# A change to a kernel

A Trainium2 kernel in raw Bass for eight cores. Each change is traced through the code before it is run; then its result is given, and at the end why.

## The inputs

From the reference program:

~~~python
kernel_name = 'mk_hybrid_d2_jaxref_r8_1127d9'
~~~

The reference program's inputs, by name, type and shape, before any split over the cores:

~~~text
L0_attn_a_resid_pre: float32 [8, 256, 256]
L0_attn_a_Wq: float32 [2048, 256]
L0_attn_a_Wk: float32 [2048, 256]
L0_attn_a_Wv: float32 [2048, 256]
L0_attn_a_Wo: float32 [256, 2048]
L0_attn_b_attn_norm_w: float32 [256]
L0_attn_b_Wq: float32 [256, 256]
L0_attn_b_Wk: float32 [256, 256]
L0_attn_b_Wv: float32 [256, 256]
L0_attn_b_Wg: float32 [256, 256]
L0_attn_b_Wo: float32 [256, 256]
L0_attn_b_conv_wq: float32 [256, 4]
L0_attn_b_conv_wk: float32 [256, 4]
L0_attn_b_conv_wv: float32 [256, 4]
L0_attn_b_gnorm_w: float32 [32]
L0_attn_b_mlp_norm_w: float32 [256]
L0_attn_b_W_gate: float32 [256, 704]
L0_attn_b_W_down: float32 [352, 256]
L0_ffn_router_w: float32 [16, 256]
L0_ffn_w_gate: float32 [16, 256, 176]
L0_ffn_w_up: float32 [16, 256, 176]
L0_ffn_w_down: float32 [16, 176, 256]
L0_ffn_sh_gate: float32 [256, 704]
L0_ffn_sh_up: float32 [256, 704]
L0_ffn_sh_down: float32 [704, 256]
L0_ffn_sh_gate_w: float32 [256, 1]
L1_attn_a_Wq: float32 [2048, 256]
L1_attn_a_Wk: float32 [2048, 256]
L1_attn_a_Wv: float32 [2048, 256]
L1_attn_a_Wg: float32 [2048, 256]
L1_attn_a_Wo: float32 [256, 2048]
L1_attn_a_Ws1: float32 [16, 256]
L1_attn_a_Ws2: float32 [1024, 16]
L1_attn_a_bs2: float32 [1024]
L1_attn_a_g_norm_weight: float32 [128]
L1_attn_b_norm_w: float32 [256]
L1_attn_b_select_proj_w: float32 [256, 256]
L1_attn_b_select_proj_b: float32 [256]
L1_attn_b_select_gate: float32 [256]
L1_attn_b_x_proj_w: float32 [384, 256]
L1_attn_b_dt_proj_w: float32 [256, 128]
L1_attn_b_dt_proj_b: float32 [256]
L1_attn_b_A_log: float32 [256, 128]
L1_attn_b_D_param: float32 [256]
L1_attn_b_out_proj_w: float32 [256, 256]
L1_ffn_gate_w: float32 [8, 256]
L1_ffn_w1: float32 [8, 176, 256]
L1_ffn_w2: float32 [8, 256, 176]
L1_ffn_w3: float32 [8, 176, 256]
L1_ffn_sw1: float32 [352, 256]
L1_ffn_sw2: float32 [256, 352]
L1_ffn_sw3: float32 [352, 256]
~~~

## The kernel

This version passes the check below. Parts that the changes do not touch are left out, as marked.

~~~python
from contextlib import ExitStack
import numpy as np
import concourse.bass as bass
from concourse import mybir
F32 = mybir.dt.float32
BF16 = mybir.dt.bfloat16
F32R = mybir.dt.float32r
ALU = mybir.AluOpType
ACT = mybir.ActivationFunctionType
AX = mybir.AxisListType.X
P = 128
CORES = 8
S, D = 256, 256
KC = D // P
# ... lines 15 to 17 left out
class Chain:
    def __init__(self, eng, sem):
        self.eng, self.sem, self.k = eng, sem, 0
# ... lines 21 to 23 left out
    def wait(self, carrier=None):
        self.eng.wait_ge(self.sem, self.k)
        if carrier is not None:
            self.eng.memset(carrier, 0.0)
# ... lines 28 to 36 left out
class Loads:
# ... lines 38 to 61 left out
    def start(self, eng):
        for view, src, arrived in self.first:
            eng.dma_start(view, src).then_inc(arrived, 16)
class Shared:
    def __init__(self, nc, ctx, dram):
        self.nc, self.ctx, self.dram = nc, ctx, dram
        sb = lambda name, shape, dt=F32: ctx.enter_context(nc.sbuf_tensor(name, shape, dt))
        self.x = sb("x", [P, CT, D])
        self.xn = sb("xn", [P, CT, D])
        self.xT = sb("xT", [P, KC, S])
# ... lines 72 to 101 left out
    def wait_normed(self, eng):
        eng.wait_ge(self.normed, CT * self.norms)
def dve_layer_norm(nc, sh, dve, chain, x, x_taken, root_eps=None):
# ... lines 105 to 107 left out
    chain.wait(carrier=sh.scratch[:, :])
# ... lines 109 to 128 left out
def pe_residual(nc, sh, out):
    nc.tensor.matmul(out, sh.ident[:, :], sh.x[:, :, :], start=True, stop=False, skip_group_check=True)
# ... lines 131 to 135 left out
        last = nc.scalar.activation(x, out, ACT.Copy)
    last.then_inc(sh.x_taken, 1)
    sh.takes += 1
def pool_rstd(nc, sh, pool, roots=1):
# ... lines 140 to 142 left out
def pe_three(nc, bank, highs, lows, start, stop, **kw):
    nc.tensor.matmul(bank, highs[0], highs[1], start=start, stop=False, **kw)
    nc.tensor.matmul(bank, highs[0], lows[1], start=False, stop=False, **kw)
    return nc.tensor.matmul(bank, lows[0], highs[1], start=False, stop=stop, **kw)
def pool_low(nc, value, high, low):
    return nc.gpsimd.tensor_tensor(low, value, high.bitcast(F32), ALU.subtract)
def pe_features(nc, src, ident, banks, done):
    for kc in range(KC):
# ... lines 151 to 153 left out
def pe_normed_features(nc, sh, pe, banks, done, root=False):
# ... lines 155 to 157 left out
        for kc in range(KC):
# ... lines 159 to 161 left out
def pe_stay_busy(nc, sh, bank, products):
    source = sh.ident[:, :].rearrange("p (a t) -> p a t", a=1).broadcast_to([P, 4, P])
    for _ in range(products):
        nc.tensor.matmul(bank.rearrange(BANK4[len(bank.shape)], t=P), sh.ident[:, :], source, start=True, stop=True,
                         skip_group_check=True)
# ... lines 167 to 169 left out
    sh.ident_ready = sh.sem("ld_ident")
# ... lines 171 to 194 left out
def l0_attention_loads(sh):
    d, loads = sh.dram, Loads(sh.block_inputs)
    loads.keys, loads.keys_in = loads.constant(d["a0_keys"], [P, CAUSAL])
    loads.w, loads.w_in = loads.ring(d["a0_w"], A0_HEADS, A0_RING, 4 * D)
    return loads
def l0_attention_block(nc, sh, loads, following):
# ... lines 201 to 205 left out
    RING = A0_RING
    SPLIT = 6
    SLOPES = [2.0 ** (-8.0 * (h + 1) / H) for h in range(H)]
    s = lambda name: sh.sem(f"a0_{name}")
    w_in, keys = loads.w_in, loads.keys
# ... lines 211 to 216 left out
    with ExitStack() as ctx:
        sb = lambda name, shape, dt=F32: ctx.enter_context(nc.sbuf_tensor(f"a0_{name}", shape, dt))
        ps = lambda name, shape: ctx.enter_context(nc.psum_tensor(f"a0_{name}", shape, F32))
        w = loads.w.rearrange("p r (a m) -> p r a m", a=4)
        w_h, w_l = (sb(f"w_{n}", [P, SPLIT, 4, D], F32R) for n in "hl")
# ... lines 222 to 235 left out
        def _(sp):
            sh.wait_normed(sp)
            sh.clear_old(sp)
            for h in range(RING, H):
                sp.wait_ge(qk_low, h - RING + 1)
                sp.wait_ge(vo_low, h - RING + 1)
                sp.dma_start(loads.w[:, h % RING, :], d["a0_w"][h]).then_inc(w_in[h][0], 16)
            following.start(sp)
        @block.tensor
        def _(pe):
            def project_qk(h):
# ... lines 247 to 250 left out
                for a in range(2):
                    for kc in range(KC):
                        last = pe_three(nc, qkb[h % 2][:, a, :], (part(w_h, a, kc), x_h[:, kc, :]),
                                        (part(w_l, a, kc), x_l[:, kc, :]), kc == 0, kc == KC - 1)
                last.then_inc(qk_done, 1)
            def project_v(pair, j):
# ... lines 257 to 261 left out
                for kc in range(KC):
                    tokens = slice(j * P, (j + 1) * P)
                    last = pe_three(nc, vb[pair % 2][:, j, :].rearrange("p (a e) -> p a e", a=2),
                                    (x_h[:, kc, tokens], both(w_h, kc)), (x_l[:, kc, tokens], both(w_l, kc)),
                                    kc == 0, kc == KC - 1, skip_group_check=True)
                last.then_inc(v_done, 1)
            def scores(h):
# ... lines 269 to 272 left out
                for half, (c0, c1) in enumerate(QCOLS):
                    last = nc.tensor.matmul(score[h % 2][:, c0:c1], q[:, h % 2, half * P:(half + 1) * P],
                                            k[:, h % 2, 0:(half + 1) * P], start=True, stop=True, skip_group_check=True)
# ... lines 276 to 282 left out
            def values(h):
# ... lines 284 to 287 left out
                nc.tensor.matmul(zb[:, 0, :], v[:, h // 2 % 2, 0, h % 2, :], probsT[:, h % 2, 0:S], start=True, stop=False,
                                 skip_group_check=True)
                nc.tensor.matmul(zb[:, 0, P:S], v[:, h // 2 % 2, 1, h % 2, :], probsT[:, h % 2, S:CAUSAL], start=False, stop=True,
                                 skip_group_check=True).then_inc(z_done, 1)
            def output(h):
                pe.wait_ge(z_ready, h + 1)
                pe.wait_ge(vo_low, h + 1)
                for j in range(CT):
                    tokens = slice(j * P, (j + 1) * P)
                    last = pe_three(nc, out[:, j, :], (z_h[:, h % 2, tokens], w_h[:, h % SPLIT, 3, :]),
                                    (z_l[:, h % 2, tokens], w_l[:, h % SPLIT, 3, :]),
                                    False, h == H - 1, skip_group_check=True)
# ... lines 300 to 327 left out
        def _(act):
            def high_qk(h):
                act.wait_ge(*w_in[h])
                if h >= SPLIT:
                    act.wait_ge(qk_done, h - SPLIT + 1)
                nc.scalar.activation(w_h[:, h % SPLIT, 0:2, :], w[:, h % RING, 0:2, :], ACT.Copy).then_inc(qk_high, 1)
            def high_vo(h):
                if h >= SPLIT:
                    act.wait_ge(wo_done, h - SPLIT + 1)
                nc.scalar.activation(w_h[:, h % SPLIT, 2:4, :], w[:, h % RING, 2:4, :], ACT.Copy).then_inc(vo_high, 1)
# ... lines 338 to 386 left out
        def _(pool):
            def low_qk(h):
                pool.wait_ge(qk_high, h + 1)
                pool_low(nc, w[:, h % RING, 0:2, :], w_h[:, h % SPLIT, 0:2, :], w_l[:, h % SPLIT, 0:2, :]).then_inc(qk_low, 1)
# ... lines 391 to 409 left out
        def _(dve):
            chain = sh.chain
            def low_vo(h):
                dve.wait_ge(vo_high, h + 1)
                nc.vector.tensor_tensor(w_l[:, h % SPLIT, 2:4, :], w[:, h % RING, 2:4, :],
                                        w_h[:, h % SPLIT, 2:4, :].bitcast(F32), ALU.subtract).then_inc(vo_low, 1)
# ... lines 416 to 472 left out
def ffn_loads(sh, weights, router, sel, experts, n_tiles, shared, gated):
    loads = Loads(sh.ffn_inputs)
    loads.router, loads.router_in = loads.constant(router, [P, KC, experts + gated])
    loads.w, loads.w_in = loads.ring(weights, n_tiles, FFN_RING, 2 * KC * P + D)
    loads.onehot, loads.onehot_in = loads.constant(sel, [P, (n_tiles - shared) * P], BF16)
    return loads
def ffn_block(nc, sh, loads, following, table_next, root_eps, tag, weights, experts, top, n_tiles, shared, gated):
    E, T, SHARED = experts, n_tiles, shared
    R = E + gated
# ... lines 482 to 487 stand in the diff
    w, w_in, rt, onehot = loads.w, loads.w_in, loads.router, loads.onehot
    xT_banked, xT_even, xT_odd, x_high, x_low = s("xT_banked"), s("xT_even"), s("xT_odd"), s("x_high"), s("x_low")
    logits_done, shifted, exps_done, parts_ready = s("logits"), s("shifted"), s("exps"), s("parts")
    shares_banked, shares_ready, shared_added = s("shares_banked"), s("shares"), s("shared_added")
    w_high, w_low, half_done = s("w_high"), s("w_low"), s("half_done")
    gu_done, silu_done, act_done, bcast_done = s("gu_done"), s("silu_done"), s("act_done"), s("bcast_done")
    hidden_done, hidden_high, hidden_low = s("hidden_done"), s("hidden_high"), s("hidden_low")
    down_done, init, x_final = s("down_done"), s("init"), s("x_final")
    with ExitStack() as ctx:
        sb = lambda name, shape, dt=F32: ctx.enter_context(nc.sbuf_tensor(f"{tag}_{name}", shape, dt))
        ps = lambda name, shape, dt=F32: ctx.enter_context(nc.psum_tensor(f"{tag}_{name}", shape, dt))
        GU = 2 * KC * P
        w_h, w_l = sb("w_h", [P, SPLITS, GU + D], F32R), sb("w_l", [P, SPLITS, GU + D], F32R)
# ... lines 501 to 506 stand in the diff
        parts = sb("parts", [P, CT, P], BF16)
        shares = sb("shares", [P, S], BF16)
        gu = [ps(f"gu{i}", [P, 2, S]) for i in range(BANKS)]
        bcast = [ps(f"bcast{i}", [P, 2 * S]) for i in range(2)]
        out = [ps(f"out{j}", [P, D]) for j in range(CT)]
        routed = lambda i, n: bcast[1][:, 64 * i:64 * i + CT * n].rearrange("p (j r) -> p j r", j=CT)
        logits, exps, rest, share, left = routed(0, R), routed(1, R), routed(2, E + pad), routed(3, E), routed(4, E)
        total = bcast[1][:, 64 * 5:64 * 5 + CT]
        turned = bcast[0][:, 0:S // 2].bitcast(BF16)
# ... lines 516 to 524 stand in the diff
        def _(sp):
# ... lines 526 to 532 stand in the diff
                rows = sh.dram["out"].rearrange("(j p) d -> p j d", p=P)
                for j in range(CT):
                    sp.wait_ge(x_final, j + 1)
                    sp.dma_start(rows[:, j, :], sh.x[:, j, :]).then_inc(sh.out_done, 16)
        @block.tensor
# ... lines 538 to 568 stand in the diff
            pe_normed_features(nc, sh, pe, (gu[0][:, 0, :], gu[1][:, 0, :]), xT_banked)
            if not gated:
                for j in range(CT):
                    nc.tensor.matmul(out[j][:, :], sh.ident[:, :], sh.x[:, j, :], start=True, stop=False, skip_group_check=True)
            pe.wait_ge(xT_even, 1)
            pe.wait_ge(xT_odd, 1)
            pe.wait_ge(*loads.router_in)
            for j in range(CT):
                for kc in range(KC):
# ... lines 578 to 585 stand in the diff
                    gate_up(t + AHEAD)
                if t == SHARED - 1:
                    pe.wait_ge(shares_ready, 1)
                    pe.wait_ge(*loads.onehot_in)
                    broadcast(SHARED)
                    broadcast(SHARED + 1)
                if t >= SHARED and t + 2 < T:
                    broadcast(t + 2)
                project(t)
                if t == SHARED - 2:
# ... lines 596 to 599 left out
            pe_stay_busy(nc, sh, bcast[(T - SHARED) % 2][:, :], 3 if following.first else 0)
        @block.scalar
        def _(act):
            def high(t):
                act.wait_ge(*w_in[t])
                if t >= SPLITS:
                    act.wait_ge(down_done, t - SPLITS + 1)
                nc.scalar.activation(w_h[:, t % SPLITS, :], w[:, t % RING, :], ACT.Copy).then_inc(w_high, 1)
            def silu(t):
                act.wait_ge(gu_done, t + 1)
                if t >= BANKS:
                    act.wait_ge(hidden_done, t - BANKS + 1)
                nc.scalar.activation(act_g[:, t % BANKS, :], gu[t % BANKS][:, 0, :], ACT.Silu).then_inc(silu_done, 1)
            def high_hidden(t):
                act.wait_ge(hidden_done, t + 1)
                if t >= HIDDEN:
# ... lines 616 to 642 stand in the diff
                if t + AHEAD < T:
                    silu(t + AHEAD)
            if table_next:
                act_first_table(nc, sh)
            if following.first and not gated:
                act_finish(nc, sh, act, [(sh.x[:, j, :], out[j][:, :]) for j in range(CT)])
        @block.gpsimd
        def _(pool):
            nc.gpsimd.memset(parts[:, :, :], 0.0).then_inc(init, 1)
# ... lines 652 to 661 stand in the diff
        def _(dve):
            chain = sh.chain
            link = chain.link
            def wide(v, n):
                return v.rearrange("p (j a) -> p j a", a=1).broadcast_to([P, CT, n])
# ... lines 667 to 673 stand in the diff
                                            ALU.mult).then_inc(act_done, 1)
# ... lines 675 to 684 stand in the diff
                link(nc.vector.tensor_reduce(total[:, :], exps[:, :, 0:E], AX, ALU.add))
                link(nc.vector.reciprocal(inv[:, :], total[:, :]))
                link(nc.vector.tensor_tensor(probs[:, :, 0:E], exps[:, :, 0:E], wide(inv[:, :], E), ALU.mult),
                     carrier=sh.scratch[:, :])
                for j in range(CT):
                    chain.mark(nc.vector.max(best[:, j, :], probs[:, j, :]))
# ... lines 691 to 712 left out
            nc.vector.tensor_copy(sh.xT[:, 1, :], gu[1][:, 0, :]).then_inc(xT_odd, 1)
            for kc in range(KC):
                dve.wait_ge(x_high, kc + 1)
                nc.vector.tensor_tensor(x_l[:, kc, :], gu[kc][:, 0, :], x_h[:, kc, :].bitcast(F32), ALU.subtract).then_inc(x_low, 1)
# ... lines 717 to 719 left out
                link(nc.vector.tensor_scalar(logit[:, :, E], logits[:, :, E], -1.0, None, ALU.mult))
            nc.vector.tensor_tensor(logit[:, :, 0:E], logits[:, :, 0:E], wide(top1[:, :], E), ALU.subtract).then_inc(shifted, 1)
            dve.wait_ge(init, 2)
            dve.wait_ge(exps_done, 1)
            best_of()
# ... lines 725 to 736 stand in the diff
                if gated and t == SHARED - 1:
                    dve.wait_ge(down_done, SHARED)
                    for j in range(CT):
                        nc.vector.scalar_tensor_tensor(out=sh.x[:, j, :], in0=out[j][:, :], scalar=gate[:, j:j + 1],
                                                       in1=sh.x[:, j, :], op0=ALU.mult, op1=ALU.add).then_inc(shared_added, 1)
                if t + AHEAD < T:
                    activate(t + AHEAD)
                if t == SHARED - 2:
                    dve.wait_ge(shares_banked, 1)
                    nc.vector.tensor_copy(shares[:, :], turned).then_inc(shares_ready, 1)
                    weigh(SHARED)
            banked = ((half_done, 1), (down_done, T))
# ... lines 749 to 767 left out
def retention_loads(sh):
    d, loads = sh.dram, Loads(sh.block_inputs)
    c = loads.constant
    loads.cols, loads.cols_in = c(d["rt_cols"], [P, KC, 3 * RT_TAPS + 3])
# ... lines 772 to 779 left out
def retention_block(nc, sh, loads, following):
    H, DK, TAPS, EPS, MT = RT_HEADS, D // RT_HEADS, RT_TAPS, 1e-5, RT_MT
# ... lines 782 to 787 left out
    w_high, w_low = s("w_high"), s("w_low")
# ... lines 789 to 796 left out
    gate_done, act_ready, hidden_ready, down_done = s("gate_done"), s("act_ready"), s("hidden_ready"), s("down_done")
    with ExitStack() as ctx:
        sb = lambda name, shape, dt=F32: ctx.enter_context(nc.sbuf_tensor(f"rt_{name}", shape, dt))
        ps = lambda name: ctx.enter_context(nc.psum_tensor(f"rt_{name}", [P, 2, 2 * S], F32))
        wqkvg, wo, w_gate, w_down = loads.wqkvg, loads.wo, loads.w_gate, loads.w_down
        swap, rope, decay, cols = loads.swap, loads.rope, loads.decay, loads.cols
# ... lines 803 to 806 left out
        w_h, w_l = (sb(f"w_{n}", [P, 3, KC, D], F32R) for n in "hl")
# ... lines 808 to 821 left out
        act_g = sb("act_g", [P, MT, S])
# ... lines 823 to 825 left out
        both = lambda bank: bank[:, :, 0:S]
# ... lines 827 to 835 left out
        def _(pe):
# ... lines 837 to 840 left out
            for a, bank in enumerate((Bk, C, E)):
                pe.wait_ge(w_low, a + 1)
                for m in range(KC):
                    for kc in range(KC):
                        cols_m = slice(m * P, (m + 1) * P)
                        last = pe_three(nc, bank[:, m, 0:S], (w_h[:, a, kc, cols_m], x_h[:, kc, :]),
                                        (w_l[:, a, kc, cols_m], x_l[:, kc, :]), kc == 0, kc == KC - 1)
# ... lines 848 to 852 left out
            def convolve_v(j):
                pe.wait_ge(raw_ready, 3)
                for m in range(KC):
                    for i in range(TAPS):
                        last = nc.tensor.matmul(E[:, j, m * P:(m + 1) * P], raw[:, 2, m, j * P + i:(j + 1) * P + i],
                                                taps[:, m, i, :], start=i == 0, stop=i == TAPS - 1, skip_group_check=True)
# ... lines 859 to 863 left out
            def scores(m):
# ... lines 865 to 867 left out
                for kb in range(CT):
                    for i in range(HT):
                        rows = slice(DK * i, DK * (i + 1))
                        last = nc.tensor.matmul(score[i][:, kb * S:kb * S + S - kb * P], turned[rows, 1, m, kb * P:(kb + 1) * P],
                                                turned[rows, 0, m, kb * P:S], start=True, stop=True, skip_group_check=True)
                        if kb == CT - 1:
                            last.then_inc(a_done, 1)
            def values(m):
                pe.wait_ge(a_ready, HT * (m + 1))
                for kb in range(CT):
                    for i in range(HT):
                        h = HT * m + i
                        last = nc.tensor.matmul(E[DK * i:DK * (i + 1), m, kb * P:S], v[:, kb, h * DK:(h + 1) * DK],
                                                ad[:, i, (0, S)[kb]:(S, CAUSAL)[kb]], start=kb == 0, stop=kb == CT - 1,
                                                skip_group_check=True)
# ... lines 883 to 894 left out
            for j in range(CT):
                for kc in range(KC):
                    last = nc.tensor.matmul(A[:, j, 0:D], sh.xT[:, kc, j * P:(j + 1) * P], wqkvg[:, 3, kc, :],
# ... lines 898 to 915 left out
            for kc in range(KC):
                pe.wait_ge(turned_ready, kc + 1)
                for j in range(CT):
                    last = nc.tensor.matmul(A[:, j, 0:D], featT[:, kc, j * P:(j + 1) * P], wo_scaled[:, kc, :],
                                            start=kc == 0, stop=kc == KC - 1, skip_group_check=True)
# ... lines 921 to 935 left out
            for j in range(CT):
                nc.tensor.matmul(E[:, j, 0:D], sh.ident[:, :], sh.x[:, j, :], start=True, stop=False, skip_group_check=True)
                nc.tensor.matmul(E[:, j, 0:D], sh.ident[:, :], hh[:, j, :], start=False, stop=False, skip_group_check=True)
            for t in range(MT):
                pe.wait_ge(hidden_ready, t + 1)
                for j in range(CT):
                    last = nc.tensor.matmul(E[:, j, 0:D], act_g[:, t, j * P:(j + 1) * P], w_down[:, t, :],
                                            start=False, stop=t == MT - 1, skip_group_check=True)
            last.then_inc(down_done, 1)
            pe_stay_busy(nc, sh, A[:, 0, :], 3)
        @block.scalar
        def _(act):
# ... lines 948 to 952 left out
            for a in range(3):
                nc.scalar.activation(w_h[:, a, :, :], wqkvg[:, a, :, :], ACT.Copy).then_inc(w_high, 1)
            act.wait_ge(*loads.cols_in)
            act.wait_ge(init, 1)
            for kc in range(KC):
                act.wait_ge(xT_banked, kc + 1)
                nc.scalar.activation(x_h[:, kc, :], A[:, kc, 0:S], ACT.Copy, scale=cols[:, kc, 12:13]).then_inc(x_high, 1)
            for kc in range(KC):
                act.wait_ge(x_low, kc + 1)
                last = nc.scalar.activation(sh.xT[:, kc, :], A[:, kc, 0:S], ACT.Copy, scale=cols[:, kc, 12:13])
# ... lines 963 to 987 left out
            for kc in range(KC):
                last = nc.scalar.activation(featT[:, kc, :], Bk[:, kc, 0:S], ACT.Copy, scale=cols[:, kc, 13:14])
            last.then_inc(turned_ready, 1)
            for t, bank in enumerate((A, Bk, C)):
                act.wait_ge(gate_done, t + 1)
                nc.scalar.activation(act_g[:, t, :], bank[:, 0, 0:S], ACT.Silu).then_inc(act_ready, 1)
# ... lines 994 to 996 left out
        def _(pool):
# ... lines 998 to 1002 left out
            for a in range(3):
                pool.wait_ge(w_high, a + 1)
                pool_low(nc, wqkvg[:, a, :, :], w_h[:, a, :, :], w_l[:, a, :, :]).then_inc(w_low, 1)
            pool.wait_ge(*loads.cols_in)
            for m in range(KC):
                for i in range(TAPS):
                    last = nc.gpsimd.tensor_scalar(taps[:, m, i, :], sh.ident[:, :], cols[:, m, 2 * TAPS + i:2 * TAPS + i + 1],
# ... lines 1010 to 1012 left out
            for kc in range(KC):
                last = nc.gpsimd.tensor_scalar(wo_scaled[:, kc, :], wo[:, kc, :], cols[:, kc, 14:15], 1.0, ALU.mult, ALU.mult)
# ... lines 1015 to 1026 left out
        def _(dve):
# ... lines 1028 to 1036 left out
            for kc in range(KC):
                dve.wait_ge(x_high, kc + 1)
                nc.vector.scalar_tensor_tensor(out=x_l[:, kc, :], in0=A[:, kc, 0:S], scalar=cols[:, kc, 12:13],
                                               in1=x_h[:, kc, :].bitcast(F32), op0=ALU.mult,
                                               op1=ALU.subtract).then_inc(x_low, 1)
            for a in range(2):
                dve.wait_ge(raw_ready, a + 1)
                for i in range(TAPS):
                    for m in range(KC):
                        tap = cols[:, m, a * TAPS + i:a * TAPS + i + 1]
# ... lines 1047 to 1094 left out
            for t, bank in enumerate((A, Bk, C)):
                dve.wait_ge(act_ready, t + 1)
                nc.vector.tensor_tensor(act_g[:, t, :], act_g[:, t, :], bank[:, 1, 0:S], ALU.mult).then_inc(hidden_ready, 1)
            dve.wait_ge(down_done, 1)
            dve_layer_norm(nc, sh, dve, chain, both(E), True)
A1_HEADS, A1_RING, A1_SLOTS, A1_LOW = 16, 6, 64, 16
def l1_attention_loads(sh):
# ... lines 1102 to 1105 left out
    loads.w, loads.w_in = loads.ring(d["a1_w"], A1_HEADS, A1_RING, 5 * D)
# ... lines 1107 to 1109 left out
def l1_attention_block(nc, sh, loads, following):
# ... lines 1111 to 1113 left out
    RA = R + 1
    RING = A1_RING
    SPLIT = 3
    WV, WO, W_END = 2 * D, 4 * D, 5 * D
# ... lines 1118 to 1120 left out
    w_in = loads.w_in
    xT_banked, x_high, xT_ready, x_low = s("xT_banked"), s("x_high"), s("xT_ready"), s("x_low")
    w_high, w_low = s("w_high"), s("w_low")
# ... lines 1124 to 1137 left out
    with ExitStack() as ctx:
        sb = lambda name, shape, dt=F32: ctx.enter_context(nc.sbuf_tensor(f"a1_{name}", shape, dt))
        ps = lambda name: ctx.enter_context(nc.psum_tensor(f"a1_{name}_bank", [P, 2 * S], F32))
        w, ws1, ws2, rope, masks, gn = loads.w, loads.ws1, loads.ws2, loads.rope, loads.masks, loads.gn
        w_h, w_l = (sb(f"w_{n}", [P, SPLIT, WO], F32R) for n in "hl")
# ... lines 1143 to 1146 left out
        low = sb("low", [RA, S])
# ... lines 1148 to 1176 left out
        def _(sp):
            sh.wait_normed(sp)
            sh.clear_old(sp)
            for h in range(RING, H):
                sp.wait_ge(wo_low, h - RING + 1)
                sp.dma_start(w[:, h % RING, :], d["a1_w"][h]).then_inc(w_in[h][0], 16)
            following.start(sp)
        @block.tensor
        def _(pe):
            def project_qk(h):
                pe.wait_ge(w_low, 2 * h + 1)
                if h:
                    pe.wait_ge(qk_swapped, h)
                for a_ in range(2):
                    for kc in range(KC):
                        cols = slice(a_ * D + kc * P, a_ * D + (kc + 1) * P)
                        last = pe_three(nc, pair[:, a_, :], (w_h[:, h % SPLIT, cols], x_h[:, kc, :]),
                                        (w_l[:, h % SPLIT, cols], x_l[:, kc, :]), kc == 0, kc == KC - 1)
                last.then_inc(qk_done, 1)
            def project_vg(h, j):
                pe.wait_ge(w_low, 2 * h + 2)
# ... lines 1198 to 1201 left out
                for kc in range(KC):
                    last = pe_three(nc, vg[:, j, :, :], (x_h[:, kc, tokens], both(w_h, kc)),
                                    (x_l[:, kc, tokens], both(w_l, kc)), kc == 0, kc == KC - 1,
                                    skip_group_check=True)
                if j == CT - 1:
                    last.then_inc(vg_done, 1)
            def slots(group, t):
                if group:
                    pe.wait_ge(ok_read, t + 1)
                for j in range(CT):
                    last = nc.tensor.matmul(slotb[:, j, :], low[:, j * P:(j + 1) * P],
                                            ws2[:, group * GROUP * M:(group + 1) * GROUP * M],
                                            start=True, stop=True, skip_group_check=True)
                last.then_inc(slot_done, 1)
            def slot_sums(h):
# ... lines 1217 to 1221 left out
                nc.tensor.matmul(sumb, masks[:, 1, 0:P], es(h), start=True, stop=False, skip_group_check=True)
                nc.tensor.matmul(sumb[:, 1, :], ones[:, :], es(h)[:, 0, :], start=False, stop=True,
                                 skip_group_check=True).then_inc(sum_done, 1)
# ... lines 1225 to 1228 left out
            def causal_products(bank, keys, queries):
                for kb in range(CT):
                    last = nc.tensor.matmul(bank[:, kb * S:kb * S + S - kb * P], keys[:, kb * P:(kb + 1) * P],
                                            queries[:, kb * P:S], start=True, stop=True, skip_group_check=True)
# ... lines 1233 to 1241 left out
            def ok_products(h):
# ... lines 1243 to 1245 left out
                for half in range(CT):
                    for kb in range(half + 1):
                        last = nc.tensor.matmul(okb[:, half, :], key_block(a, half, kb), es(h)[:, kb, :],
                                                start=kb == 0, stop=kb == half, skip_group_check=True)
# ... lines 1250 to 1260 left out
            def o_products(h):
# ... lines 1262 to 1265 left out
                for half in range(CT):
                    for kb in range(half + 1):
                        last = nc.tensor.matmul(o_bank[:, half * DH:(half + 1) * DH], key_block(w2, half, kb),
                                                v[:, h % 2, kb, :], start=kb == 0, stop=kb == half, skip_group_check=True)
# ... lines 1270 to 1277 left out
            def output(h):
                pe.wait_ge(oT_ready, h + 1)
                pe.wait_ge(wo_low, h + 1)
                for j in range(CT):
                    tokens = slice(j * P, (j + 1) * P)
                    last = pe_three(nc, out[:, j, :], (oT_h[:, tokens], wo_h[:, h % SPLIT, :]),
                                    (oT_l[:, tokens], wo_l[:, h % SPLIT, :]),
                                    False, h == H - 1, skip_group_check=True)
# ... lines 1286 to 1292 left out
            for kc in range(KC):
                last = nc.tensor.matmul(o_bank[0:R, 0:S], ws1[:, kc, :], sh.xT[:, kc, :], start=kc == 0, stop=kc == KC - 1)
# ... lines 1295 to 1339 left out
        def _(act):
# ... lines 1341 to 1362 left out
            def high(h, part):
                cols = slice(part * WV, (part + 1) * WV)
                act.wait_ge(*w_in[h])
                if h >= SPLIT:
                    act.wait_ge(vg_done, h - SPLIT + 1)
                nc.scalar.activation(w_h[:, h % SPLIT, cols], w[:, h % RING, cols], ACT.Copy).then_inc(w_high, 1)
# ... lines 1369 to 1387 left out
            def high_wo(h):
                if h >= SPLIT:
                    act.wait_ge(wo_done, h - SPLIT + 1)
                nc.scalar.activation(wo_h[:, h % SPLIT, :], w[:, h % RING, WO:W_END], ACT.Copy).then_inc(wo_high, 1)
            act.wait_ge(sh.var_ready, sh.norms)
            high(0, 0)
# ... lines 1394 to 1396 left out
            for kc, bank in enumerate((qk_bank, vg_bank)):
                act.wait_ge(x_low, kc + 1)
                nc.scalar.activation(sh.xT[:, kc, :], bank[:, 0:S], ACT.Copy).then_inc(xT_ready, 1)
            high(0, 1)
            high(1, 0)
            act.wait_ge(init, 3)
            act.wait_ge(low_done, 1)
            nc.scalar.activation(low[0:R, :], o_bank[0:R, 0:S], ACT.Copy).then_inc(low_ready, 1)
            swap_qk(0)
            high(1, 1)
            high(2, 0)
            high(2, 1)
# ... lines 1409 to 1413 left out
            for t in range(H + 2):
# ... lines 1415 to 1418 left out
                if t + 3 < H:
                    high(t + 3, 0)
                    high(t + 3, 1)
# ... lines 1422 to 1439 left out
        def _(pool):
            nc.gpsimd.memset(low[:, :], 1.0).then_inc(init, 1)
# ... lines 1442 to 1452 left out
            def low_w(h, part):
                cols = slice(part * WV, (part + 1) * WV)
                pool.wait_ge(w_high, 2 * h + part + 1)
                pool_low(nc, w[:, h % RING, cols], w_h[:, h % SPLIT, cols], w_l[:, h % SPLIT, cols]).then_inc(w_low, 1)
            def low_wo(h):
                pool.wait_ge(wo_high, h + 1)
                pool_low(nc, w[:, h % RING, WO:W_END], wo_h[:, h % SPLIT, :], wo_l[:, h % SPLIT, :]).then_inc(wo_low, 1)
# ... lines 1460 to 1580 left out
def ssm_loads(sh):
    d, loads = sh.dram, Loads(sh.block_inputs)
    c = loads.constant
    loads.cols, loads.cols_in = c(d["ss_cols"], [P, KC, 5])
# ... lines 1585 to 1592 left out
def ssm_block(nc, sh, loads, following):
# ... lines 1594 to 1596 left out
    DEEP, SLOTS, BANKS, CROWS = 4, 2, 2, 6
# ... lines 1598 to 1600 left out
    products = lambda k: sum(j <= k for j in direct)
# ... lines 1602 to 1621 left out
    with ExitStack() as ctx:
        sb = lambda name, shape, dt=F32: ctx.enter_context(nc.sbuf_tensor(f"ss_{name}", shape, dt))
        ps = lambda name: ctx.enter_context(nc.psum_tensor(f"ss_{name}", [P, 2, S], F32))
        w_sel, w_delta, w_bc, w_dt, w_out = loads.w_sel, loads.w_delta, loads.w_bc, loads.w_dt, loads.w_out
        onehot, cols, a_log = loads.onehot, loads.cols, loads.a_log
# ... lines 1627 to 1630 left out
        z, e, w1, low, dt, u = (sb(n, [P, KC, S]) for n in ("z", "e", "w1", "low", "dt", "u"))
# ... lines 1632 to 1640 left out
        b_rows, spare, y = [ps(f"b_rows{i}") for i in range(BANKS)], ps("spare"), ps("y")
# ... lines 1642 to 1663 left out
        def _(pe):
# ... lines 1665 to 1668 left out
            for m in range(KC):
                for kc in range(KC):
                    last = nc.tensor.matmul(selected[:, m, :], w_sel[:, kc, m * P:(m + 1) * P], sh.xT[:, kc, :],
                                            start=kc == 0, stop=kc == KC - 1, skip_group_check=True)
            last.then_inc(select_done, 1)
            pe_stay_busy(nc, sh, spare[:, :, :], 2)
            def project_rows(unit):
                bank, bc, g0 = UNITS[unit]
                for g in range(2):
                    for kc in range(KC):
                        last = nc.tensor.matmul(bank[0:ROWS, g, :], w_bc[:, kc, bc * G + g0 + g, :], xg[:, kc, :],
                                                start=kc == 0, stop=kc == KC - 1, skip_group_check=True)
# ... lines 1681 to 1688 left out
            for m in range(KC):
                last = nc.tensor.matmul(step[:, m, :], w_dt[:, m * P:(m + 1) * P], delta[:, :], start=True, stop=True,
                                        skip_group_check=True)
# ... lines 1692 to 1698 left out
            for half in range(CT):
                for kc in range(KC):
                    last = nc.tensor.matmul(b_turned[:, half, :].rearrange("p (g r) -> p g r", g=G),
                                            xg[:, kc, half * P:(half + 1) * P], w_bc[:, kc, 0:G, 0:RN],
                                            start=kc == 0, stop=kc == KC - 1, skip_group_check=True)
# ... lines 1704 to 1725 left out
            def spread_b(n):
# ... lines 1727 to 1730 left out
                if n >= BANKS:
                    pe.wait_ge(dbu_ready, n - BANKS + 1)
                for i in range(2):
                    g, r = divmod(2 * k + i, RN)
                    last = nc.tensor.matmul(b_rows[n % BANKS][:, i, :], onehot[:, r, :], packed[:, g, :],
                                            start=True, stop=True, skip_group_check=True)
                last.then_inc(b_spread, 1)
            def add(k):
# ... lines 1739 to 1741 left out
                for i in range(2):
                    if k == PAIRS - 1:
                        pe.wait_ge(last_hc, i + 1)
                    for m in range(KC):
                        last = nc.tensor.matmul(y[:, m, :], sh.ident[:, :], hc[:, k % DEEP, i, m, :],
                                                start=k == 0 and i == 0 and m == 0, stop=k == PAIRS - 1 and i == 1,
                                                skip_group_check=True)
# ... lines 1749 to 1751 left out
            for k in range(PAIRS):
                if k + 1 in direct:
                    spread_b(direct.index(k + 1))
# ... lines 1755 to 1761 left out
            for j in range(CT):
                nc.tensor.matmul(b_rows[j][:, 0, :], sh.ident[:, :], sh.x[:, j, :], start=True, stop=False, skip_group_check=True)
            add(PAIRS - 1)
            pe.wait_ge(*loads.w_out_in)
            for kc in range(KC):
                pe.wait_ge(y_ready, kc + 1)
                for j in range(CT):
                    last = nc.tensor.matmul(b_rows[j][:, 0, :], yT[:, kc, j * P:(j + 1) * P], w_out[:, kc, :],
                                            start=False, stop=kc == KC - 1, skip_group_check=True)
# ... lines 1771 to 1774 left out
        def _(act):
# ... lines 1776 to 1780 left out
            for kc in range(KC):
                last = nc.scalar.activation(sh.xT[:, kc, :], x_turned[:, kc, 0, :], ACT.Copy, scale=cols[:, kc, 0:1])
            last.then_inc(xT_ready, 1)
            act.wait_ge(select_done, 1)
            for m in range(KC):
                last = nc.scalar.activation(mask[:, m, :], selected[:, m, :], ACT.Sigmoid, scale=cols[:, m, 2:3],
# ... lines 1787 to 1791 left out
            def high(b):
                bank, _, g0 = UNITS[2 * b]
                act.wait_ge(bc_done, 2 * b + 1)
                nc.scalar.activation(packed[:, g0:g0 + 2, :], bank[0:ROWS, :, :], ACT.Copy).then_inc(high_ready, 1)
# ... lines 1796 to 1810 left out
            high(0)
            act.wait_ge(dt_sum, 1)
            nc.scalar.activation(flat(low[:, :, :]), flat(w1[:, :, :]), ACT.Ln).then_inc(dt_ln, 1)
# ... lines 1814 to 1843 left out
            for k in range(PAIRS):
# ... lines 1845 to 1852 left out
                if k == 0:
                    high(1)
# ... lines 1855 to 1873 left out
        def _(dve):
# ... lines 1875 to 1877 left out
            nc.vector.tensor_tensor(gated_bias[:, :], cols[:, :, 1], cols[:, :, 2], ALU.mult).then_inc(bias_ready, 1)
# ... lines 1879 to 1884 left out
            nc.vector.tensor_tensor(flat(xg[:, :, :]), flat(mask[:, :, :]), flat(sh.xT[:, :, :]), ALU.mult).then_inc(xg_ready, 1)
# ... lines 1886 to 1897 left out
            for m in range(KC):
                nc.vector.tensor_scalar(z[:, m, :], step[:, m, :], cols[:, m, 3:4], None, ALU.add).then_inc(dt_in, 1)
# ... lines 1900 to 2042 left out
def pack_ffn(gates, ups, downs):
    def whole(a, axis):
        short = -a.shape[axis] % P
        return np.pad(a, [(0, short if ax == axis else 0) for ax in range(2)])
# ... lines 2047 to 2076 left out
        sh = Shared(nc, ctx, d)
# ... lines 2078 to 2112 left out
~~~

## The check

Each version is built for the chip and then run in the instruction-level simulator with its race detector on. The run must end, and the outputs must be finite and agree with the reference within bounds. A version can fail by a data race, a semaphore race, a deadlock, NaN or inf, wrong values, a read of memory that it has not written, or a refusal by the build. The simulator fills memory that was never written with NaN and refuses most reads of bytes that still belong to an earlier tile.

## Change 1, to the kernel above

~~~diff
--- before.py
+++ after.py
@@ -482,6 +482,7 @@
     AHEAD = 4
     BANKS, RING, SPLITS = 4, FFN_RING, 7
     HIDDEN = 4
+    WHOLE_IN, WHOLE_HIDDEN = (0,), (0, T - 2, T - 1)
     pad = max(8 - top, 4)
     assert 3 * E <= P
     s = lambda name: sh.sem(f"{tag}_{name}")
@@ -501,6 +502,7 @@
         x_h, x_l = sb("x_h", [P, KC, S], F32R), sb("x_l", [P, KC, S], F32R)
         act_g = sb("act_g", [P, BANKS, S])
         hidden_h, hidden_l = sb("hidden_h", [P, HIDDEN, S], F32R), sb("hidden_l", [P, HIDDEN, S], F32R)
+        hidden_w = sb("hidden_w", [P, len(WHOLE_HIDDEN), S])
         logit = sb("logit", [P, CT, R])
         top1, inv, gate = sb("top1", [P, CT]), sb("inv", [P, CT]), sb("gate", [P, CT])
         probs, best = sb("probs", [P, CT, E + pad]), sb("best", [P, CT, 8])
@@ -516,9 +518,20 @@
         def hidden(t):
             return gu[t % BANKS][:, 1, :] if t < SHARED else bcast[(t - SHARED) % 2][:, 0:S]
         block = sh.block
+        def whole(t):
+            return hidden_w[:, WHOLE_HIDDEN.index(t), :]
+        def split_weights(t):
+            return t + 1 - sum(u <= t for u in WHOLE_IN)
+        def split_hiddens(t):
+            return t + 1 - sum(u <= t for u in WHOLE_HIDDEN)
+        def wait_hidden(eng, t):
+            if t in WHOLE_HIDDEN:
+                eng.wait_ge(hidden_done, t + 1)
+            else:
+                eng.wait_ge(hidden_low, split_hiddens(t))
         def wait_freed(eng, t):
             if t < SHARED:
-                eng.wait_ge(hidden_low, t + 1)
+                wait_hidden(eng, t)
             else:
                 eng.wait_ge(act_done, t - SHARED + 1)
         @block.sync
@@ -526,7 +539,10 @@
             sh.wait_normed(sp)
             sh.clear_old(sp)
             for t in range(RING, T):
-                sp.wait_ge(w_low, t - RING + 1)
+                if t - RING in WHOLE_IN:
+                    sp.wait_ge(down_done, t - RING + 1)
+                else:
+                    sp.wait_ge(w_low, split_weights(t - RING))
                 sp.dma_start(w[:, t % RING, :], weights[t]).then_inc(w_in[t][0], 16)
             following.start(sp)
             if not following.first:
@@ -538,31 +554,42 @@
         def _(pe):
             def gate_up(t):
                 i, slot = t % BANKS, t % SPLITS
-                pe.wait_ge(w_low, t + 1)
+                if t in WHOLE_IN:
+                    pe.wait_ge(*w_in[t])
+                else:
+                    pe.wait_ge(w_low, split_weights(t))
                 if t >= BANKS:
                     wait_freed(pe, t - BANKS)
                 for a in range(2):
                     for kc in range(KC):
                         cols = slice((a * KC + kc) * P, (a * KC + kc + 1) * P)
+                        if t in WHOLE_IN:
+                            last = nc.tensor.matmul(gu[i][:, a, :], w[:, t % RING, cols], sh.xT[:, kc, :],
+                                                    start=kc == 0, stop=kc == KC - 1)
+                            continue
                         last = pe_three(nc, gu[i][:, a, :], (w_h[:, slot, cols], x_h[:, kc, :]),
                                         (w_l[:, slot, cols], x_l[:, kc, :]), kc == 0, kc == KC - 1)
                 last.then_inc(gu_done, 1)
             def broadcast(t):
                 k = t - SHARED
                 if k >= 2:
-                    pe.wait_ge(hidden_low, t - 1)
+                    wait_hidden(pe, t - 2)
                 nc.tensor.matmul(bcast[k % 2][:, 0:S], onehot[:, k * P:(k + 1) * P], shares[:, :],
                                  start=True, stop=True).then_inc(bcast_done, 1)
             def project(t):
-                pe.wait_ge(hidden_low, t + 1)
+                wait_hidden(pe, t)
                 if gated and t == SHARED:
                     pe.wait_ge(shared_added, CT)
                 starts, ends = (0, SHARED) if gated else (), (SHARED - 1, T - 1) if gated else (T - 1,)
                 for j in range(CT):
                     cols = slice(j * P, (j + 1) * P)
-                    last = pe_three(nc, out[j][:, :], (hidden_h[:, t % HIDDEN, cols], w_h[:, t % SPLITS, GU:GU + D]),
-                                    (hidden_l[:, t % HIDDEN, cols], w_l[:, t % SPLITS, GU:GU + D]),
-                                    t in starts, t in ends, skip_group_check=True)
+                    if t in WHOLE_HIDDEN:
+                        last = nc.tensor.matmul(out[j][:, :], whole(t)[:, cols], w[:, t % RING, GU:GU + D],
+                                                start=t in starts, stop=t in ends, skip_group_check=True)
+                    else:
+                        last = pe_three(nc, out[j][:, :], (hidden_h[:, t % HIDDEN, cols], w_h[:, t % SPLITS, GU:GU + D]),
+                                        (hidden_l[:, t % HIDDEN, cols], w_l[:, t % SPLITS, GU:GU + D]),
+                                        t in starts, t in ends, skip_group_check=True)
                     if t == T - 1 and j == 0:
                         last.then_inc(half_done, 1)
                 last.then_inc(down_done, 1)
@@ -578,8 +605,9 @@
                     last = nc.tensor.matmul(logits[:, j, :], sh.xT[:, kc, j * P:(j + 1) * P], rt[:, kc, :],
                                             start=kc == 0, stop=kc == KC - 1, skip_group_check=True)
             last.then_inc(logits_done, 1)
+            gate_up(0)
             pe.wait_ge(x_low, KC)
-            for t in range(AHEAD):
+            for t in range(1, AHEAD):
                 gate_up(t)
             for t in range(T):
                 if t + AHEAD < T:
@@ -616,27 +644,25 @@
                     act.wait_ge(down_done, t - HIDDEN + 1)
                 nc.scalar.activation(hidden_h[:, t % HIDDEN, :], hidden(t), ACT.Copy).then_inc(hidden_high, 1)
             act.wait_ge(sh.var_ready, sh.norms)
-            high(0)
+            high(1)
             act.wait_ge(xT_banked, 1)
             nc.scalar.activation(sh.xT[:, 0, :], gu[0][:, 0, :], ACT.Copy).then_inc(xT_even, 1)
             nc.scalar.activation(x_h[:, 0, :], gu[0][:, 0, :], ACT.Copy).then_inc(x_high, 1)
             act.wait_ge(xT_odd, 1)
             nc.scalar.activation(x_h[:, 1, :], gu[1][:, 0, :], ACT.Copy).then_inc(x_high, 1)
-            high(1)
             high(2)
+            high(3)
             act.wait_ge(shifted, 1)
             nc.scalar.activation(exps[:, :, :], logit[:, :, :], ACT.Exp).then_inc(exps_done, 1)
-            high(3)
             high(4)
             silu(0)
             high(5)
             silu(1)
-            high_hidden(0)
             silu(2)
             high_hidden(1)
             silu(3)
             for t in range(T):
-                if t and t + 1 < T:
+                if t and t + 1 < T and t + 1 not in WHOLE_HIDDEN:
                     high_hidden(t + 1)
                 if t + 6 < T:
                     high(t + 6)
@@ -652,10 +678,11 @@
             nc.gpsimd.memset(probs[:, :, :], -1.0).then_inc(init, 1)
             def low(t):
                 slot = t % SPLITS
-                pool.wait_ge(w_high, t + 1)
+                pool.wait_ge(w_high, split_weights(t))
                 pool_low(nc, w[:, t % RING, :], w_h[:, slot, :], w_l[:, slot, :]).then_inc(w_low, 1)
             for t in range(T):
-                low(t)
+                if t not in WHOLE_IN:
+                    low(t)
             if following.first:
                 pool_rstd(nc, sh, pool, 1 if root_eps is None else 2)
         @block.vector
@@ -667,7 +694,7 @@
             def activate(t):
                 dve.wait_ge(silu_done, t + 1)
                 if t < SHARED:
-                    nc.vector.tensor_tensor(hidden(t), act_g[:, t % BANKS, :], gu[t % BANKS][:, 1, :],
+                    nc.vector.tensor_tensor(whole(t) if t in WHOLE_HIDDEN else hidden(t), act_g[:, t % BANKS, :], gu[t % BANKS][:, 1, :],
                                             ALU.mult).then_inc(hidden_done, 1)
                 else:
                     nc.vector.tensor_tensor(act_g[:, t % BANKS, :], act_g[:, t % BANKS, :], gu[t % BANKS][:, 1, :],
@@ -675,10 +702,10 @@
             def weigh(t):
                 dve.wait_ge(bcast_done, t - SHARED + 1)
                 dve.wait_ge(act_done, t - SHARED + 1)
-                nc.vector.tensor_tensor(hidden(t), act_g[:, t % BANKS, :], bcast[(t - SHARED) % 2][:, 0:S],
+                nc.vector.tensor_tensor(whole(t) if t in WHOLE_HIDDEN else hidden(t), act_g[:, t % BANKS, :], bcast[(t - SHARED) % 2][:, 0:S],
                                         ALU.mult).then_inc(hidden_done, 1)
             def low_hidden(t):
-                dve.wait_ge(hidden_high, t + 1)
+                dve.wait_ge(hidden_high, split_hiddens(t))
                 nc.vector.tensor_tensor(hidden_l[:, t % HIDDEN, :], hidden(t), hidden_h[:, t % HIDDEN, :].bitcast(F32),
                                         ALU.subtract).then_inc(hidden_low, 1)
             def best_of():
@@ -725,12 +752,11 @@
             activate(0)
             take_share()
             activate(1)
-            low_hidden(0)
             activate(2)
             split_share()
             activate(3)
             for t in range(T):
-                if t + 1 < T:
+                if t + 1 < T and t + 1 not in WHOLE_HIDDEN:
                     low_hidden(t + 1)
                 if t >= SHARED - 1 and t + 2 < T:
                     weigh(t + 2)
~~~

### Trace

1. The hunks in order:
 - Constants `WHOLE_IN = (0,)` and `WHOLE_HIDDEN = (0, T - 2, T - 1)`.
 - A new SBUF buffer `hidden_w` of [128, 3, 256] fp32, 3 KiB per partition.
 - Helpers `whole`, `split_weights`, `split_hiddens` and `wait_hidden`; `wait_freed` now goes through `wait_hidden`.
 - SP: the refill of the slot of tile 0 waits on `down_done`, the others on a renumbered `w_low`.
 - PE `gate_up`: tile 0 waits on `w_in[0]` and multiplies `w` by `sh.xT` in fp32.
 - PE `broadcast` and `project`: waits go through `wait_hidden`; whole tiles use one fp32 matmul.
 - PE main: `gate_up(0)` moves above `pe.wait_ge(x_low, KC)`.
 - ACT: `high(0)`, `high_hidden(0)` and the last two `high_hidden` go; the other `high` calls move up.
 - Pool: `low(0)` goes; the wait is renumbered.
 - DVE: `activate` and `weigh` write `hidden_w` for whole tiles; `low_hidden` is skipped and renumbered.

2. Weight counts. `split_weights(t)` is 0 for t=0, 1 for t=1, 2 for t=2 and T-1 for t=T-1. ACT now issues `high(1)`, `high(2)`, `high(3)`, `high(4)`, `high(5)`, then `high(t + 6)` from 6. The first `w_high` increment is therefore tile 1, and pool `low(1)` waits for 1. `gate_up(1)` waits for `w_low` 1, `gate_up(4)` for 4 and `gate_up(T-1)` for T-1. These numbers agree.

3. Hidden counts. `split_hiddens(1)` = 1, `split_hiddens(2)` = 2 and `split_hiddens(T-3)` = T-3. ACT issues `high_hidden(1)` ahead of its loop and `high_hidden(t + 1)` for 2..T-3 inside it. DVE issues `low_hidden(1)` at loop t=0 and continues to T-3. At t=T-3 and t=T-2 both skip. `hidden_done` still rises once per tile, since `activate` and `weigh` keep their increments, so `hidden_done >= t + 1` names tile t.

4. Does the refill of slot 0 overwrite weights still in use? Tile 0 reads `w[:, 0, ...]` in `gate_up(0)` and in `project(0)`. SP waits for `down_done` 1, which the last matmul of `project(0)` raises, and the Trainium skill's TensorE page states that MATMULs end in program order. Tiles T-2 and T-1 read `w` directly in `project`; no later tile of this ring refills their slots provided the ring has at least two. PE met `w_in` for them through `w_high` and `w_low`. Their weights are safe.

5. Can the new `down_done` wait on SP form a cycle? `w_in[RING]` now needs `project(0)`, which needs `gate_up(4)` and `hidden_done` 1, hence `silu(0)`. On ACT `high(4)` stands before `silu(0)`. With a ring of 4 that would cycle. With a ring of 5, `high(5)` comes after `silu(0)`; `project(0)` needs only `silu(0)`, `activate(0)` and weights 1 to 4, so it proceeds. The value of `FFN_RING` is in a left-out line, and no verdict is drawn from it.

6. `project` for whole tiles: `whole(t)[:, cols]` is [128, 128] fp32 and `w[:, slot, GU:GU + D]` is [128, 256] fp32, both in SBUF; the output is 1 KiB of one PSUM bank. Writers of `hidden_w`: slot 0 by `activate(0)`, slots 1 and 2 by `weigh(T-2)` and `weigh(T-1)`, each raising `hidden_done`. PE waits for 1, T-1 and T respectively. Each slot is written before it is read, and no slot is reused inside the block.

7. Bank reuse through `wait_freed(pe, 0)`: `gate_up(4)` overwrites `gu[0]`. The readers of tile 0 there are `silu(0)` (half 0) and `activate(0)` (half 1). `activate(0)` waits for `silu_done` 1 and raises `hidden_done` to 1, so both reads precede the overwrite. `pe_stay_busy` at the end writes the bank of tile T-2, whose only DVE reader, `weigh(T-2)`, is met by `project(T-2)` waiting on `hidden_done` T-1. Both reuses are ordered.

8. The moved `gate_up(0)`. Operands first: `sh.xT[:, 0, :]` is written by ACT before `xT_even`, `sh.xT[:, 1, :]` by DVE before `xT_odd`, and PE waits for both before the logits. `w_in[0]` covers the weights. The inputs are present.

9. Its output: the first matmul writes `gu[0][:, 0, :]`. That is the place where `pe_normed_features(nc, sh, pe, (gu[0][:, 0, :], gu[1][:, 0, :]), xT_banked)` put the turned features. Who still reads them? ACT runs `sh.xT[:, 0, :]` from `gu[0]` with `.then_inc(xT_even, 1)`, and only afterwards `nc.scalar.activation(x_h[:, 0, :], gu[0][:, 0, :], ACT.Copy)`, raising `x_high`. DVE raises `xT_odd` at its copy of `gu[1]`, then does `dve.wait_ge(x_high, kc + 1)` and `tensor_tensor(x_l[:, 0, :], gu[0][:, 0, :], ...)`, raising `x_low`. So two reads of `gu[0]` lie after the signals that PE has waited for.

10. Is there any other edge from those reads to the matmul? PE waits, in order, for `xT_even` 1, `xT_odd` 1, `router_in` and, inside `gate_up(0)`, `w_in[0]`. With t=0 the line `if t >= BANKS` is false, so `wait_freed` is skipped. `router_in` and `w_in[0]` are DMA arrivals and say nothing about ACT or DVE. The logits matmuls write `bcast[1]` and carry no wait for `x_high` or `x_low`. The edge used before was `pe.wait_ge(x_low, KC)`, which covered both reads, since `x_low` follows `x_high`; it now comes after `gate_up(0)`.

11. Does the order hold by engine timing? The Trainium skill's overview says that engines run in parallel unless a semaphore stands between them, and its PSUM page says that a TensorE write beside a ScalarE or VectorE read in one bank × quadrant collides. Here the addresses are the same too: `gu[0][:, 0, :]` on all 128 partitions. The four small logits matmuls give no guarantee. If the write lands first, `x_h[:, 0, :]` or `x_l[:, 0, :]` would take gate products instead of features, a value consequence of the same fault.

12. Weighing. The counts, the ring refill, `hidden_w` and bank reuse hold on the printed lines; the ring size stays open. The PE write of `gu[0]` against the ACT read for `x_h` and the DVE read for `x_l` has no ordering on any schedule, and it occurs early in the first run of this block. The forecast is a data race reported on the `gu[0]` PSUM bank.

Verdict before the run: it fails with a data race (chance of passing: 5 in 100).

### Result

The version failed with a data race.

~~~text
PsumBankConflict: PSUM bank conflict (core 0): PE WRITE(f01_gu0) and the earlier Activation READ(f01_gu0) both use PSUM bank 0, partitions 0-31, and nothing orders them: the earlier instruction is Activation instruction #112 and engine PE is only synchronized with Activation instructions through #111.
Prior Instruction I-2231 : ACT Activation out=[dt.float32r@f01_x_h_set:[[512, 128], [1, 256]]] in=[dt.float32@f01_gu0_set:[[512, 128], [1, 256]], 0, 1, 0] func=ActivationFunctionType.Copy  update:S[f01_x_high]++1
Current Instruction I-1609 :  PE Matmult wait:S[ffn_slot0_in]>=16 out=[dt.float32@f01_gu0_set:[[512, 128], [1, 256]]] in=[dt.float32@xT_set:[[512, 128], [1, 256]], dt.float32@ffn_inputs_set+34:[[6434, 128], [1, 128]]] start_tensor_calc=True stop_tensor_calc=False tile_size=(128, 128) tile_position=(0, 0) 
~~~

## Trying a fix

Steps 9 and 10 found it: Activation instruction #112, the read of `f01_gu0` into `x_h`, lies one past the #111 that PE has met. Waiting for `x_low` 1 before `gate_up(0)` covers it and the DVE read; only `gate_up(1)` needs `KC`.

~~~diff
--- before.py
+++ after.py
@@ -606,4 +606,5 @@
                                             start=kc == 0, stop=kc == KC - 1, skip_group_check=True)
             last.then_inc(logits_done, 1)
+            pe.wait_ge(x_low, 1)
             gate_up(0)
             pe.wait_ge(x_low, KC)
~~~

The first `x_low` increment follows the DVE read of `gu[0]`, which itself waited for `x_high` 1, so both readers precede the write. `gate_up(0)` touches no other feature bank. The second increment comes later from the same DVE loop, so the count is safe, and neither reader needs `gate_up(0)`, so no cycle arises. The risk left is a hidden second fault in the ring refill or the whole tiles; the printed counts agree, which favours a pass. Chance of passing: 86 in 100.

The patched version passed the check.

The pass confirms the ordering under the check; the version was not run on a chip. The added wait cures the fault: it covers both readers of `gu[0]`. It keeps `gate_up(0)` ahead of the full `x_low` wait and gives up only its overlap with those two reads. "only `gate_up(1)` needs `KC`" is false: `gate_up(2)` and `gate_up(3)` read both halves of `x_h` and `x_l` too.

## Why change 1 failed

The deciding rule is in the message and in the Trainium skill's PSUM page: accesses by two engines to one bank and quadrant must be ordered. Before the change `pe.wait_ge(x_low, KC)` stood ahead of every `gate_up` call and protected these lines. On a chip, by that page, an overlap raises `PSUM_COLLISION` and mostly corrupts the read; a write landing first would also replace the features. Chip run: not run.

The trace in hindsight. The forecast was right. Steps 9 and 10 decided it. The message names the ACT read; the DVE read for `x_l` is equally uncovered by the printed lines of the failing version, though not reported.

Two steps are loose. Step 1 says that the other `high` calls move up: only `high(1)` and `high(3)` do, while `high(2)`, `high(4)`, `high(5)` and `high(t + 6)` keep their places. Step 5's "only" leaves out the weights of tile 0 itself, which wait on no refill. The recounts hold: `split_weights(T-1)` is T-1, `split_hiddens(T-3)` is T-3, and `hidden_w` takes 3 KiB per partition.

Step 5 left `FFN_RING` open because its line is left out. The patched version keeps the SP wait on `down_done` and ends its run, so that wait makes no cycle there. The same pass bears out the counts of steps 2 and 3 under the check.

To carry over. When a matmul is moved ahead of a wait, list every access by another engine to the PSUM bank and quadrants it writes, and check that the remaining waits cover the last such access on each engine, not merely the read that produced the matmul's own operands.
